# A change to a kernel

A Trainium2 kernel in Tile. Each change is traced through the code before it is run; then its result is given, and at the end why.

## The kernel

This version passes the check below. Parts that the changes do not touch are left out, as marked.

~~~python
import math
from contextlib import ExitStack
import concourse.bass as bass
import concourse.tile as tile
from concourse import mybir
from concourse.masks import make_identity
from concourse._compat import with_exitstack
F32 = mybir.dt.float32
F16 = mybir.dt.float16
BF16 = mybir.dt.bfloat16
I32 = mybir.dt.int32
AF = mybir.ActivationFunctionType
ALU = mybir.AluOpType
AX = mybir.AxisListType
PSUM = bass.MemoryType.PSUM
P = 128
PACK = 8
BITS = 4
MAXQ = 15
EPS = 1e-5
CB = 512
@with_exitstack
def general_block(
    ctx: ExitStack, tc, x, wqkv, bqkv, wo, bo, g_qw, g_sc, g_qz, g_idx, u_qw, u_sc, u_qz, u_idx,
    d_qw, d_sc, d_qz, d_idx, out, xt, ident,
):
    nc = tc.nc
    B, S, H = x.shape
    D = wo.shape[0]
    INTER = g_qw.shape[1]
    NTOK = B * S
    TB = 512
    NB = NTOK // TB
    TPB = TB // P
    KC = H // P
    FC = (INTER + P - 1) // P
    NCB = (INTER + CB - 1) // CB
    FPB = CB // P
    QT = S // P
    BPS = S // TB
    ISD = 1.0 / math.sqrt(D)
    def fw(fc):
        return min(P, INTER - fc * P)
    of = out.flatten_outer_dims()
    const = ctx.enter_context(tc.tile_pool(name="g_const", bufs=1))
    xnp = ctx.enter_context(tc.tile_pool(name="g_xnp", bufs=2))
    small = ctx.enter_context(tc.tile_pool(name="g_small", bufs=4))
    ps_mm = ctx.enter_context(tc.tile_pool(name="g_ps_mm", bufs=2, space=PSUM))
    ps_acc = ctx.enter_context(tc.tile_pool(name="g_ps_acc", bufs=2, space=PSUM))
    ps_tr = ctx.enter_context(tc.tile_pool(name="g_ps_tr", bufs=2, space=PSUM))
    wg = {}
    wu = {}
    for n in range(NCB):
        w = min(CB, INTER - n * CB)
        for kc in range(KC):
            wg[kc, n] = const.tile([P, w], F32, tag=f"wg{kc}_{n}", name=f"wg{kc}_{n}")
            wu[kc, n] = const.tile([P, w], F32, tag=f"wu{kc}_{n}", name=f"wu{kc}_{n}")
    wd = [const.tile([P, H], F32, tag=f"wd{fc}", name=f"wd{fc}") for fc in range(FC)]
    hG = [
        const.tile([P, min(4, FC - 4 * g), TB], F32, tag=f"hG{g}", name=f"hG{g}") for g in range((FC + 3) // 4)
    ]
    hT = [hG[fc // 4][:, fc % 4, :] for fc in range(FC)]
    wqkv_sb = const.tile([P, KC, 3 * D], F32, tag="wqkv", name="wqkv_sb")
    wo_sb = const.tile([P, H], F32, tag="wo", name="wo_sb")
    bo_sb = const.tile([P, H], F32, tag="bo", name="bo_sb")
    bqk_sb = const.tile([P, 2], F32, tag="bqk", name="bqk_sb")
    bv_sb = const.tile([P, D], F32, tag="bv", name="bv_sb")
    def norm_t(blk):
        mv = small.tile([P, TPB, 2], F32, tag="mv", name=f"mv_{blk}")
        for i in range(TPB):
            st = small.tile([P, 6], F32, tag="st", name=f"st_{blk}_{i}")
            nc.vector.bn_stats(st, xt[blk * TPB + i])
            nc.vector.bn_aggr(mv[:, i, :], st)
        ve = small.tile([P, TPB], F32, tag="ve", name=f"ve_{blk}")
        nc.vector.tensor_scalar(ve, mv[:, :, 1], EPS, None, ALU.add)
        sd = small.tile([P, TPB], F32, tag="sd", name=f"sd_{blk}")
        nc.scalar.activation(sd, ve, AF.Sqrt)
        r0 = small.tile([P, TPB], F32, tag="r0", name=f"r0_{blk}")
        nc.vector.reciprocal(r0, sd)
        t = small.tile([P, TPB], F32, tag="t", name=f"t_{blk}")
        nc.vector.tensor_mul(t, r0, r0)
        nc.vector.tensor_mul(t, t, ve)
        nc.vector.tensor_scalar(t, t, -0.5, 1.5, ALU.mult, ALU.add)
        r = small.tile([P, TPB], F32, tag="r", name=f"r_{blk}")
        nc.vector.tensor_mul(r, r0, t)
        xnT = xnp.tile([P, KC, TB], F32, tag="xnT", name=f"xnT_{blk}")
        for i in range(TPB):
            xn = xnp.tile([P, H], F32, tag="xn", name=f"xn_{blk}_{i}")
            nc.vector.tensor_scalar(
                xn, xt[blk * TPB + i], mv[:, i, 0:1], r[:, i : i + 1], ALU.subtract, ALU.mult
            )
            pt = ps_tr.tile([P, KC, P], F32, tag="tr", name=f"pt_{blk}_{i}")
            for kc in range(KC):
                nc.tensor.transpose(pt[:, kc, :], xn[:, kc * P : (kc + 1) * P], ident)
            nc.vector.tensor_copy(xnT[:, :, i * P : (i + 1) * P], pt)
        return xnT
    def gate_up(blk, xnT, dq=None):
        for fc in range(FC):
            w = fw(fc)
            n, c = fc // FPB, (fc % FPB) * P
            gu = ps_mm.tile([P, 2 * TB], F32, tag="mm", name=f"gu_{blk}_{fc}")
# ... lines 102 to 112 left out
            sg = xnp.tile([P, TB], F32, tag="sg", name=f"sg_{blk}_{fc}")
            nc.scalar.activation(sg[:w], gu[:w, 0:TB], AF.Silu)
            nc.vector.tensor_mul(hT[fc][:w], sg[:w], gu[:w, TB : 2 * TB])
    def down(blk, store):
        for i in range(TPB):
            t = blk * TPB + i
            po = ps_acc.tile([P, H], F32, tag="acc", name=f"po_{blk}_{i}")
# ... lines 120 to 131 left out
    GW = {"g": (0, g_sc, g_qz, g_idx), "u": (32, u_sc, u_qz, u_idx), "d": (64, d_sc, d_qz, d_idx)}
    NG = {k: v[1].shape[0] for k, v in GW.items()}
    NP = 64 + NG["d"]
    with tc.tile_pool(name="g_dqc", bufs=1) as dqc, tc.tile_pool(name="g_dqp", bufs=2) as dqp:
        s_all = dqc.tile([NP, INTER], F32, tag="s_all", name="s_all")
        z_all = dqc.tile([NP, INTER], BF16, tag="z_all", name="z_all")
        oh = dqc.tile([NP, INTER], F32, tag="oh", name="oh")
        ohb = dqc.tile([NP, INTER], BF16, tag="ohb", name="ohb")
        sh = dqc.tile([P, 1], I32, tag="sh", name="sh")
        with tc.tile_pool(name="g_prep", bufs=1) as prep:
            qz = prep.tile([NP, INTER // PACK], I32, tag="qz", name="qz")
            idx = prep.tile([NP, INTER], I32, tag="idx", name="idx")
            neg = prep.tile([NP, INTER], F32, tag="neg", name="neg")
            gno = prep.tile([NP, 1], I32, tag="gno", name="gno")
            gnf = prep.tile([NP, 1], F32, tag="gnf", name="gnf")
            ng = prep.tile([NP, 1], F32, tag="ng", name="ng")
            ng1 = prep.tile([NP, 1], F32, tag="ng1", name="ng1")
# ... lines 149 to 154 left out
            for p0, sc, zz, ix in GW.values():
                G, K = sc.shape[0], ix.shape[0]
# ... lines 157 to 176 left out
        def dequant(which, kc, c0, dest):
# ... lines 178 to 183 left out
            raw = dqp.tile([P, CB], I32, tag="raw", name=f"raw_{nm}", bufs=2)
# ... lines 185 to 190 left out
            q = dqp.tile([P, CB], I32, tag="q", name=f"q_{nm}", bufs=1)
# ... lines 192 to 194 left out
            ps = ps_tr.tile([P, CB], F32, tag="tr", name=f"ps_{nm}")
            pz = ps_acc.tile([P, CB], F32, tag="acc", name=f"pz_{nm}")
# ... lines 197 to 203 left out
            qd = dqp.tile([P, CB], F32, tag="qd", name=f"qd_{nm}", bufs=1)
            nc.vector.tensor_tensor(qd[:rows, :w], q[:rows, :w], pz[:rows, :w], ALU.subtract)
            nc.vector.tensor_tensor(dest[:rows], qd[:rows, :w], ps[:rows, :w], ALU.mult)
        def col_block(n):
            return [
                lambda which=which, kc=kc, wt=wt: dequant(which, kc, n * CB, wt[kc, n])
                for which, wt in (("g", wg), ("u", wu))
                for kc in range(KC)
            ]
# ... lines 213 to 221 left out
        for fc in range(FC):
            slots.setdefault(2 * fc + 1, []).append(lambda fc=fc: dequant("d", fc, 0, wd[fc]))
        def dq_slot(fc, half):
            for work in slots.get(2 * fc + half, []):
                work()
# ... lines 227 to 242 left out
    with tc.tile_pool(name="g_att", bufs=1) as att, tc.tile_pool(name="g_attp", bufs=2) as attp:
        for b in range(B):
            b0 = b * BPS
            qT, kT, v = [], [], []
            for j in range(BPS):
                xa = att_x[b0 + j]
                for nm, col, dst in (("q", 0, qT), ("k", 1, kT)):
                    pq = ps_acc.tile([P, TB], F32, tag="acc", name=f"p{nm}_{b}_{j}")
# ... lines 251 to 258 left out
                    tt = att.tile([P, TB], F32, tag=f"{nm}{j}", name=f"{nm}T_{b}_{j}")
                    nc.vector.tensor_scalar(tt, pq, bqk_sb[:, col : col + 1], None, ALU.add)
                    dst.append(tt)
                pv = ps_acc.tile([P, TPB, D], F32, tag="acc", name=f"pv_{b}_{j}")
# ... lines 263 to 271 left out
                vt = att.tile([P, TPB, D], F32, tag=f"v{j}", name=f"v_{b}_{j}")
# ... lines 273 to 275 left out
            def scores(i):
                sc = ps_mm.tile([P, S], F32, tag="mm", name=f"sc_{b}_{i}")
# ... lines 278 to 282 left out
                mx = small.tile([P, 1], F32, tag="mx", name=f"mx_{b}_{i}")
                nc.vector.tensor_reduce(mx, sc, AX.X, ALU.max)
                nmx = small.tile([P, 1], F32, tag="nmx", name=f"nmx_{b}_{i}")
                nc.vector.tensor_scalar(nmx, mx, -ISD, None, ALU.mult)
                pr = attp.tile([P, S], F32, tag="pr", name=f"pr_{b}_{i}")
                sm = small.tile([P, 1], F32, tag="sm", name=f"sm_{b}_{i}")
                nc.scalar.activation(pr, sc, AF.Exp, bias=nmx, scale=ISD, accum_out=sm)
                rs = small.tile([P, 1], F32, tag="rs", name=f"rs_{b}_{i}", bufs=QT)
# ... lines 291 to 294 left out
            def probs_t(i, pr):
                c = (i % TPB) * P
                for g in range(QT // 4):
                    pt = ps_tr.tile([P, 4, P], F32, tag="tr", name=f"ppt_{b}_{i}_{g}")
                    for kk in range(4):
                        kt = 4 * g + kk
                        nc.tensor.transpose(pt[:, kk, :], pr[:, kt * P : (kt + 1) * P], ident)
                    if g % 2:
                        nc.scalar.copy(hG[g][:, :, c : c + P], pt)
                    else:
                        nc.vector.tensor_copy(hG[g][:, :, c : c + P], pt)
            def attend(j, rss):
                po = ps_acc.tile([P, TB], F32, tag="acc", name=f"pav_{b}_{j}")
# ... lines 308 to 315 left out
                oT = attp.tile([P, TB], F32, tag="oT", name=f"oT_{b}_{j}")
                nc.vector.tensor_copy(oT, po)
                for i in range(TPB):
                    t = b * QT + j * TPB + i
                    pw = ps_acc.tile([P, H], F32, tag="acc", name=f"pw_{b}_{j}_{i}")
# ... lines 321 to 341 left out
SMIN, SMAX = 2.0**-14, 2.0**-6
XS = 2.0**10
HS = 2.0
QS = 2.0**4
WS = 2.0**10
OS = 2.0**-24
LNP = 14 * math.log(2.0)
class Fast:
    def __init__(self, tc, ins, out):
        self.tc, self.nc = tc, tc.nc
        (self.x, self.wqkv, self.bqkv, self.wo, self.bo, self.g_qw, self.g_sc, self.g_qz, self.g_idx,
         self.u_qw, self.u_sc, self.u_qz, self.u_idx, self.d_qw, self.d_sc, self.d_qz, self.d_idx) = ins
        self.out = out
        self.B, self.S, self.H = self.x.shape
        self.D = self.wo.shape[0]
        self.INTER = self.g_qw.shape[1]
        self.NTOK = self.B * self.S
        self.KC = self.H // P
        self.FC = (self.INTER + P - 1) // P
        self.GD = self.d_sc.shape[0]
        self.NU = self.NTOK // 512
        self.blocks = [(0, 128), (128, 128), (256, 256), (512, 512), (1024, self.INTER - 1024)]
    def hold(self, ins, anchor):
        if anchor is not None:
            self.tc.add_manual_dep(
                ins.ins, anchor.ins.name,
                mybir.DependencyInfo(mybir.DependencyClass.NoSync, mybir.DependencyReason.DATA),
                reason="order of issue",
            )
        return ins
    def fw(self, fc):
        return min(P, self.INTER - fc * P)
    def load_x(self, p, anchor=None):
        xf = self.x.flatten_outer_dims()
        ins = self.nc.sync.dma_start(
            self.xp[p], xf[2 * p * P : 2 * (p + 1) * P, :].rearrange("(t p) c -> p t c", p=P)
        )
        self.hold(ins, anchor)
    def before(self, const, ctx):
        nc, tc = self.nc, self.tc
        KC, FC, H, INTER, GD = self.KC, self.FC, self.H, self.INTER, self.GD
        FCP = FC * P
        xf = self.x.flatten_outer_dims()
        pre = ctx.enter_context(tc.tile_pool(name="pre", bufs=1))
        pps = ctx.enter_context(tc.tile_pool(name="pre_ps", bufs=1, space=PSUM))
        self.xp = [const.tile([P, 2, H], F32, tag=f"x{i}", name=f"x{i}") for i in range(self.NTOK // P // 2)]
        self.xt = [self.xp[i // 2][:, i % 2, :] for i in range(self.NTOK // P)]
        for i in range(4):
            eng = nc.sync if i % 2 == 0 else nc.scalar
            eng.dma_start(self.xt[i], xf[i * P : (i + 1) * P, :])
        flat = lambda s: s.rearrange("g c -> (g c)").rearrange("(p j) -> p j", p=P)
        ga = pre.tile([P, 2, KC], I32, name="ga")
        gd = pre.tile([32, INTER // 32], I32, name="gd")
        nc.gpsimd.dma_start(ga[:, 0, :], self.g_idx.rearrange("(p j) -> p j", p=P))
        nc.gpsimd.dma_start(ga[:, 1, :], self.u_idx.rearrange("(p j) -> p j", p=P))
        nc.gpsimd.dma_start(gd, self.d_idx.rearrange("(p j) -> p j", p=32))
        sc = pre.tile([P, 2, KC * INTER // P], F32, name="sc")
        nc.sync.dma_start(sc[:, 0, :], flat(self.g_sc))
        nc.sync.dma_start(sc[:, 1, :], flat(self.u_sc))
        nr = (GD - 1) * H // P
        self.sd = const.tile([P, 2, nr], F32, tag="sd", name="sd")
        for j in range(2):
            nc.sync.dma_start(self.sd[:, j, :], flat(self.d_sc[j : GD - 1 + j, :]))
        NP = 64 + GD
        self.gw = {"g": (0, KC), "u": (32, KC), "d": (64, GD)}
        self.raw0 = self.xp[7].bitcast(I32)
        self.s_all = [self.xp[5].rearrange("p t c -> p (t c)"), self.xp[6].rearrange("p t c -> p (t c)")]
        cut = self.s_all[0].shape[1]
        nc.vector.memset(self.s_all[1][:, INTER - cut : FCP - cut], SMAX)
        for kc in range(KC):
            self.load_raw([("g", kc, 0), ("u", kc, 0)], P, self.raw0[:, :, kc * P : (kc + 1) * P])
            if kc == 1:
                for k, s in (("g", self.g_sc), ("u", self.u_sc)):
                    p0, G = self.gw[k]
                    nc.sync.dma_start(self.s_all[0][p0 : p0 + G, :], s[:, :cut])
                    nc.sync.dma_start(self.s_all[1][p0 : p0 + G, : INTER - cut], s[:, cut:])
        self.ident = const.tile([P, P], F32, tag="ident", name="ident")
        make_identity(nc, self.ident)
        self.sh = const.tile([P, 1], I32, tag="sh", name="sh")
        nc.gpsimd.iota(self.sh, pattern=[[0, 1]], base=0, channel_multiplier=1)
        nc.vector.tensor_scalar(self.sh, self.sh, PACK - 1, 2, ALU.bitwise_and, ALU.logical_shift_left)
        self.qz = const.tile([NP, INTER // PACK], I32, tag="qz", name="qz")
        nc.vector.memset(self.qz, 0)
        for k, z in (("g", self.g_qz), ("u", self.u_qz), ("d", self.d_qz)):
            p0, G = self.gw[k]
            nc.gpsimd.dma_start(self.qz[p0 : p0 + G, : z.shape[1]], z)
        pl = pre.tile([P, 1], F32, name="pl")
        nc.vector.memset(pl, 0.0)
        nc.scalar.activation(pl, pl, AF.Silu)
        ea = pre.tile([P, 2, KC], I32, name="ea")
        ed = pre.tile([32, INTER // 32], I32, name="ed")
        nc.gpsimd.iota(ea, pattern=[[0, 2], [1, KC]], base=0, channel_multiplier=KC)
        nc.gpsimd.iota(ed, pattern=[[1, INTER // 32]], base=0, channel_multiplier=INTER // 32)
        nc.vector.tensor_scalar(ea, ea, 7, None, ALU.logical_shift_right)
        nc.vector.tensor_scalar(ed, ed, 7, None, ALU.logical_shift_right)
        bad = pre.tile([P, 6], F32, name="bad")
        nea = pre.tile([P, 2, KC], F32, name="nea")
        ned = pre.tile([32, INTER // 32], F32, name="ned")
        nc.vector.memset(bad, 0.0)
        nc.vector.tensor_tensor(nea, ga, ea, ALU.not_equal)
        nc.vector.tensor_tensor(ned, gd, ed, ALU.not_equal)
        nc.vector.tensor_reduce(bad[:, 0:1], nea, AX.XY, ALU.max)
        nc.vector.tensor_reduce(bad[:32, 1:2], ned, AX.X, ALU.max)
        lim = pre.tile([P, 4], F32, name="lim")
        for j, sv in enumerate((sc.rearrange("p j r -> p (j r)"), self.sd.rearrange("p j r -> p (j r)"))):
            sq = pre.tile([P, sv.shape[1]], F32, name=f"sq{j}")
            nc.vector.tensor_tensor(sq, sv, sv, ALU.mult)
            nc.vector.tensor_reduce(lim[:, j : j + 1], sq, AX.X, ALU.min)
            nc.vector.tensor_reduce(lim[:, 2 + j : 3 + j], sq, AX.X, ALU.max)
        nc.vector.tensor_scalar(bad[:, 2:4], lim[:, 0:2], SMIN * SMIN, None, ALU.is_lt)
        nc.vector.tensor_scalar(bad[:, 4:6], lim[:, 2:4], SMAX * SMAX, None, ALU.is_gt)
        b1 = pre.tile([P, 1], F32, name="b1")
        nc.vector.tensor_reduce(b1, bad, AX.X, ALU.max)
        ones = pre.tile([P, 1], F32, name="ones")
        nc.gpsimd.memset(ones, 1.0)
        pf = pps.tile([1, 1], F32, name="pf")
        nc.tensor.matmul(pf, b1, ones, start=True, stop=True)
        self.flag = const.tile([1, 1], I32, tag="flag", name="flag")
        nc.vector.tensor_copy(self.flag, pf)
        self.small = const
        self.mv0, self.y0 = self.norm_stats(0, "f0")
    def start(self, pool):
        nc = self.nc
        KC, FC, H, INTER, GD = self.KC, self.FC, self.H, self.INTER, self.GD
        mv, y = self.mv0, self.y0
        z, sel = self.zeros(pool)
        nb = pool.tile([P, 4], F32, name="nb")
        nc.vector.scalar_tensor_tensor(nb, mv[:, :, 0], -1.0, y, ALU.mult, ALU.mult)
        tr = [self.ps.tile([P, 512], F32, tag="gu", name=f"tr{kc}", bufs=4) for kc in range(KC)]
        for i in range(4):
            xn = self.ln.tile([P, H], F32, tag="xn", name=f"xn0_{i}")
            if i % 2:
                nc.vector.tensor_scalar(
                    xn, self.xt[i], mv[:, i, 0:1], y[:, i : i + 1], ALU.subtract, ALU.mult
                )
            else:
                nc.scalar.activation(
                    xn, self.xt[i], AF.Identity, bias=nb[:, i : i + 1], scale=y[:, i : i + 1]
                )
            for kc in range(KC):
                nc.tensor.transpose(
                    tr[kc][:, i * P : (i + 1) * P], xn[:, kc * P : (kc + 1) * P], self.ident
                )
        for kc in range(KC):
            nc.scalar.copy(self.xT0[:, kc, :], tr[kc])
            nc.vector.tensor_tensor(self.xT0[:, KC + kc, :], tr[kc], self.xT0[:, kc, :], ALU.subtract)
        pz = self.ps.tile([P, 2, 512], F32, tag="d", name="pz")
        for kc in range(KC):
            c = slice(kc * P, (kc + 1) * P)
            for j, p0 in enumerate((0, 32)):
                nc.tensor.matmul(
                    pz[:, j, c], sel[p0 : p0 + KC, kc, :], z[p0 : p0 + KC, 0:P],
                    start=(kc == 0), stop=True, skip_group_check=True,
                )
            q = pool.tile([P, 2, P], I32, tag="q", name=f"q0_{kc}", bufs=2)
            nc.vector.tensor_scalar(
                q, self.raw0[:, :, c], self.sh, MAXQ, ALU.logical_shift_right, ALU.bitwise_and
            )
            nc.vector.tensor_tensor(self.iw[kc, 0], q, pz[:, :, c], ALU.subtract)
        pst = self.ps.tile([P, 2, 512], F32, tag="d", name="pst")
        sT = pool.tile([P, 2, FC, KC], F32, name="sT")
        for h, p0 in ((0, 0), (1, 32)):
            for fc in range(FC):
                s, c = self.s_all[fc // 8], fc % 8 * P
                nc.tensor.transpose(
                    pst[:, h, fc * KC : (fc + 1) * KC], s[p0 : p0 + KC, c : c + P],
                    self.ident[p0 : p0 + KC, p0 : p0 + KC],
                )
            nc.vector.tensor_copy(
                sT[:, h], pst[:, h, 0 : FC * KC].rearrange("p (f k) -> p f k", k=KC)
            )
        nc.vector.reciprocal(self.rho, sT[:, :, :, 1:KC])
        nc.vector.tensor_tensor(self.rho, self.rho, sT[:, :, :, 0 : KC - 1], ALU.mult)
        nc.vector.tensor_scalar(self.sF[:, 0, :], sT[:, 0, :, KC - 1], 1.0 / XS, None, ALU.mult)
        nc.vector.tensor_scalar(self.sF[:, 1, :], sT[:, 1, :, KC - 1], HS / XS, None, ALU.mult)
        nr = (GD - 1) * H // P
        rr = pool.tile([P, nr], F32, name="rr")
        nc.vector.reciprocal(rr, self.sd[:, 1, :])
        nc.vector.tensor_tensor(rr, rr, self.sd[:, 0, :], ALU.mult)
        nc.sync.dma_start(self.rd_d, rr)
    def norm_stats(self, u, tag):
        nc = self.nc
        mv = self.small.tile([P, 4, 2], F32, tag="mv", name=f"mv_{tag}")
        for i in range(4):
            st = self.small.tile([P, 6], F32, tag="st", name=f"st_{tag}_{i}", bufs=2)
            nc.vector.bn_stats(st, self.xt[4 * u + i])
            nc.vector.bn_aggr(mv[:, i, :], st)
        ve = self.small.tile([P, 4], F32, tag="ve", name=f"ve_{tag}")
        nc.vector.tensor_scalar(ve, mv[:, :, 1], EPS, None, ALU.add)
        y = self.small.tile([P, 4], F32, tag="y", name=f"y_{tag}")
        yi = self.small.tile([P, 4], I32, tag="yi", name=f"yi_{tag}")
        t = self.small.tile([P, 4], F32, tag="t", name=f"t_{tag}")
        nc.vector.tensor_scalar(yi, ve.bitcast(I32), 1, None, ALU.logical_shift_right)
        nc.vector.tensor_scalar(y.bitcast(I32), yi, -1.0, float(0x5F3759DF), ALU.mult, ALU.add)
        nc.vector.tensor_scalar(ve, ve, -0.5, None, ALU.mult)
        for n in range(3):
            nc.vector.tensor_tensor(t, y, y, ALU.mult)
            nc.vector.tensor_tensor(t, t, ve, ALU.mult)
            nc.vector.scalar_tensor_tensor(y, t, 1.5, y, ALU.add, ALU.mult)
        nc.vector.tensor_scalar(y, y, XS, None, ALU.mult)
        return mv, y
    def norm_t(self, u, tag, xT):
        nc = self.nc
        mv, y = self.norm_stats(u, tag)
        for i in range(4):
            xn = self.ln.tile([P, self.H], F32, tag="xn", name=f"xn_{tag}_{i}")
            nc.vector.tensor_scalar(
                xn, self.xt[4 * u + i], mv[:, i, 0:1], y[:, i : i + 1], ALU.subtract, ALU.mult
            )
            hl = self.ln.tile([P, 2, self.H], F16, tag="hl", name=f"hl_{tag}_{i}")
            nc.scalar.copy(hl[:, 0, :], xn)
            nc.gpsimd.tensor_tensor(hl[:, 1, :], xn, hl[:, 0, :], ALU.subtract)
            nc.sync.dma_start(
                xT[:, :, i * P : (i + 1) * P], hl.rearrange("p a c -> p (a c)"), transpose=True
            )
    def zeros(self, pool):
        nc = self.nc
        KC, INTER, GD = self.KC, self.INTER, self.GD
        NP, W = 64 + GD, INTER // PACK
        z = pool.tile([NP, INTER], F16, name="z")
        zw = z.rearrange("g (c j) -> g j c", j=PACK)
        h = W // 2
        for c0 in (0, h):
            zi = self.f4.tile([NP, PACK, h], I32, tag="f4", name=f"zi_{c0}")
            for j in range(PACK):
                nc.vector.tensor_scalar(
                    zi[:, j, :], self.qz[:, c0 : c0 + h], BITS * j, MAXQ,
                    ALU.logical_shift_right, ALU.bitwise_and,
                )
            nc.scalar.activation(zw[:, :, c0 : c0 + h], zi, AF.Copy, bias=1.0)
        sel = pool.tile([32 + KC, KC, P], F16, name="sel")
        for k in ("g", "u"):
            p0, G = self.gw[k]
            nc.scalar.copy(
                sel[p0 : p0 + G],
                self.ident[p0 : p0 + G, p0 : p0 + G].unsqueeze(2).to_broadcast([G, G, P]),
            )
            nc.sync.dma_start(self.z_gu["gu".index(k)], z[p0 : p0 + G, :])
        p0, G = self.gw["d"]
        nc.sync.dma_start(self.z_d, z[p0 : p0 + G, : self.H])
        return z, sel
    def load_raw(self, parts, w, raw):
        nc = self.nc
        for j, (k, kc, c0) in enumerate(parts):
            qw = {"g": self.g_qw, "u": self.u_qw, "d": self.d_qw}[k]
            ncol = qw.shape[1]
            rows = min(P, qw.shape[0] * PACK - kc * P)
            nc.sync.dma_start(
                raw[:rows, j, :w],
                bass.AP(
                    tensor=qw.tensor,
                    offset=qw.offset + kc * (P // PACK) * ncol + c0,
                    ap=[[ncol, rows // PACK], [0, PACK], [1, w]],
                ),
            )
    def unpack(self, parts, w, dest, pool):
# ... lines 598 to 600 left out
        k, kc, c0 = parts[0]
        rows = min(P, {"d": self.INTER}.get(k, self.H) - kc * P)
        raw = pool.tile([P, 2, CB], I32, tag="raw", name=f"raw_{nm}", bufs=3)
        z = pool.tile([P, 2, CB], F16, tag="zb", name=f"zb_{nm}", bufs=3)
# ... lines 605 to 611 left out
        q = pool.tile([P, 2, CB], I32, tag="q", name=f"q_{nm}", bufs=2)
        q16 = pool.tile([P, 2, CB], F16, tag="q16", name=f"q16_{nm}", bufs=2)
        nc.vector.tensor_scalar(
            q[:rows, :n, :w], raw[:rows, :n, :w], self.sh[:rows], MAXQ,
            ALU.logical_shift_right, ALU.bitwise_and,
        )
        nc.scalar.copy(q16[:rows, :n, :w], q[:rows, :n, :w])
        return nc.vector.tensor_tensor(
            dest[:rows], q16[:rows, :n, :w], z[:rows, :n, :w], ALU.subtract
        )
    def after(self, ctx):
        nc, tc = self.nc, self.tc
        KC, FC, H, INTER, GD, D = self.KC, self.FC, self.H, self.INTER, self.GD, self.D
        base = ctx.enter_context(tc.tile_pool(name="base", bufs=1))
        self.small = ctx.enter_context(tc.tile_pool(name="small", bufs=2))
        self.ln = ctx.enter_context(tc.tile_pool(name="ln", bufs=2))
        self.ff = ctx.enter_context(tc.tile_pool(name="ff", bufs=3))
        self.f4 = ctx.enter_context(tc.tile_pool(name="f4", bufs=2))
        self.xTp = ctx.enter_context(tc.tile_pool(name="xTp", bufs=2))
        self.qkp = ctx.enter_context(tc.tile_pool(name="qkp", bufs=3))
        self.ps = ctx.enter_context(tc.tile_pool(name="ps", bufs=2, space=PSUM))
        NU = self.NU
        self.wq = base.tile([P, 2, KC, 3 * D], F16, tag="wq", name="wq")
        self.woh = base.tile([P, 2, H], F16, tag="woh", name="woh")
        self.bo_sb = base.tile([P, H], F32, tag="bo", name="bo_sb")
        self.bqk = base.tile([P, 2], F32, tag="bqk", name="bqk")
        self.bv = base.tile([P, D], F32, tag="bv", name="bv")
        self.scl = base.tile([P, 1], F32, tag="scl", name="scl")
        self.gam = base.tile([P, 1], F32, tag="gam", name="gam")
        self.sd9 = base.tile([P, H], F32, tag="sd9", name="sd9")
        iwd2 = [
            base.tile([P, min(2, FC - f), H], F16, tag=f"iwd{f}", name=f"iwd{f}")
# ... lines 644 to 647 left out
        self.iw = {}
        for n, (c0, w) in reversed(list(enumerate(self.blocks))):
            for kc in range(KC):
                self.iw[kc, n] = base.tile([P, 2, w], F16, tag=f"iw{kc}_{n}", name=f"iw{kc}_{n}")
        self.rho = base.tile([P, 2, FC, KC - 1], F32, tag="rho", name="rho")
        self.sF = base.tile([P, 2, FC], F32, tag="sF", name="sF")
        self.xT0 = base.tile([P, 2 * KC, 512], F16, tag="xT0", name="xT0")
        self.z_gu = self.dram.tile([2, KC, INTER], F16, name="z_gu")
        self.z_d = self.dram.tile([GD, H], F16, name="z_d")
        self.rd_d = self.dram.tile([P, (GD - 1) * H // P], F32, name="rd_d")
        self.rd = base.tile([P, GD - 1, H], F32, tag="rd", name="rd")
        xT = {("f", 0): self.xT0}
        def norm(k, u, t=None):
            t = t if t is not None else self.xTp.tile([P, 2 * KC, 512], F16, tag="xT", name=f"xT_{k}{u}")
            self.norm_t(u, f"{k}{u}", t)
            xT[k, u] = t
        rd_row = self.rd_d.rearrange("p j -> (p j)")
        def load_rd(g):
            nc.sync.dma_start(
                self.rd[:, g : g + 3, :].rearrange("p g c -> p (g c)"),
                rd_row[g * H : (g + 3) * H].partition_broadcast(P),
            )
        with tc.tile_pool(name="dq", bufs=1, side="right") as dq:
            self.start(dq)
            def dq_block(n):
                c0, w = self.blocks[n]
                for kc in range(KC):
                    self.last = self.unpack([("g", kc, c0), ("u", kc, c0)], w, self.iw[kc, n], dq)
            def dq_down(f):
                self.unpack([("d", fc, 0) for fc in range(f, min(f + 2, FC))], H, self.iwd2[f // 2], dq)
            def hook0(fc):
# ... lines 679 to 683 left out
                if fc == 1:
                    self.load_x(2, self.last)
                    self.load_x(3, self.last)
                    self.hold(
                        nc.sync.dma_start(self.sd9, self.d_sc[GD - 1, :].partition_broadcast(P)), self.last
                    )
                    nc.vector.tensor_scalar(self.sd9, self.sd9, 0.5 / HS, None, ALU.mult)
                if fc % 2 == 0 and fc + 2 < FC:
                    dq_down(fc + 2)
                if fc in (1, 4):
                    load_rd(fc + 2)
                if fc in (0, 1, 4):
                    dq_block({0: 2, 1: 3, 4: 4}[fc])
            self.ffn(0, xT["f", 0], "a", hook0)
            norm("f", 1)
        with tc.tile_pool(name="wp", bufs=1, side="right") as wp:
            self.load_x(4, self.last)
            self.load_x(5, self.last)
            self.load_x(6, self.last)
            self.load_x(7, self.last)
            wts = self.weights(wp)
            self.ffn(1, xT["f", 1], "a", lambda fc: next(wts) if fc in (1, 5, 7) else None)
            norm("f", 2)
        with tc.tile_pool(name="att", bufs=2, side="right") as self.att:
            self.ffn(2, xT["f", 2], "a")
            norm("f", 3)
            self.ffn(3, xT["f", 3], "a")
            norm("a", 0)
            self.qkv(0, xT["a", 0])
            norm("a", 1, self.xT0)
            self.qkv(1, xT["a", 1])
            norm("a", 2)
            S, A = self.scores, self.attend
# ... lines 717 to 741 left out
    def ffn(self, u, xT, ph, hook=None):
        nc = self.nc
        KC, FC, H, GD = self.KC, self.FC, self.H, self.GD
        pd = []
        for p in range(2):
            pd.append(self.ps.tile([P, 2, H], F32, tag="d", name=f"pd_{ph}{u}_{p}"))
        for fc in range(FC):
# ... lines 749 to 752 left out
            gu = [self.ps.tile([P, 512], F32, tag="gu", name=f"gu{h}_{nm}", bufs=4) for h in range(2)]
# ... lines 754 to 770 left out
            sg = self.ff.tile([P, 512], F32, tag="sg", name=f"sg_{nm}")
# ... lines 772 to 775 left out
            hh = self.ff.tile([P, 2, 512], F16, tag="hh", name=f"hh_{nm}")
# ... lines 777 to 797 left out
        of = self.out.flatten_outer_dims()
        for p in range(2):
            y = self.f4.tile([P, 2, H], F32, tag="f4", name=f"y_{ph}{u}_{p}")
# ... lines 801 to 807 left out
    def weights(self, wp):
        nc, tc = self.nc, self.tc
        KC, H, D = self.KC, self.H, self.D
# ... lines 811 to 813 left out
        w32 = wp.tile([P, KC, 3 * D], F32, name="w32")
        wo32 = wp.tile([P, H], F32, name="wo32")
        self.hold(nc.sync.dma_start(w32, self.wqkv.rearrange("(kc p) f -> p kc f", p=P)), self.last)
        self.hold(nc.sync.dma_start(wo32, self.wo), self.last)
        b3 = wp.tile([P, 3], F32, name="b3")
        self.hold(nc.sync.dma_start(b3, self.bqkv.rearrange("(t p) -> p t", p=P)), self.last)
        wf = w32.rearrange("p k f -> p (k f)")
        mm = wp.tile([P, 6], F32, name="mm")
# ... lines 822 to 828 left out
        mn = wp.tile([P, 6], F32, name="mn")
        nc.vector.tensor_scalar(mn, mm, -1.0, None, ALU.mult)
        nc.vector.tensor_tensor(mm, mm, mn, ALU.max)
        m2 = wp.tile([P, 2], F32, name="m2")
# ... lines 833 to 835 left out
        pm = self.ps.tile([P, 512], F32, tag="gu", name="pm", bufs=4)
        nc.tensor.transpose(pm[:2, 0:P], m2, self.ident)
        m1 = wp.tile([2, 1], F32, name="m1")
        nc.vector.tensor_reduce(m1, pm[:2, 0:P], AX.X, ALU.max)
        nc.vector.tensor_scalar(m1, m1, 2.0**-40, 2.0**40, ALU.max, ALU.min)
        pw = wp.tile([2, 2], F32, name="pw")
# ... lines 842 to 847 left out
        dg = wp.tile([2, 2, 2], F32, name="dg")
        for j in range(2):
            nc.vector.tensor_scalar(dg[:, j, :], self.ident[:2, :2], pw[:, j : j + 1], None, ALU.mult)
        on2 = wp.tile([2, P], F32, name="on2")
        nc.vector.memset(on2, 1.0)
        yield
        pn = self.ps.tile([P, 512], F32, tag="gu", name="pn", bufs=4)
        nc.tensor.matmul(pn[:, 0:4], on2, dg.rearrange("p a b -> p (a b)"), start=True, stop=True)
        ms = wp.tile([P, 4], F32, name="ms")
        nc.vector.tensor_copy(ms, pn[:, 0:4])
        inv = wp.tile([P, 2], F32, name="inv")
# ... lines 859 to 875 left out
    PARTS = ((0, 0), (0, 1), (1, 0))
    def qkv(self, u, xa):
        nc = self.nc
        KC, D = self.KC, self.D
        sq = QS / (XS * WS)
        qk = self.qkp.tile([P, 2, 2, 512], F16, tag="qk", name=f"qk_{u}")
        vv = self.qkp.tile([P, 2, 4, D], F16, tag="vv", name=f"vv_{u}", bufs=4)
# ... lines 883 to 885 left out
        for c in range(2):
            pq = self.ps.tile([P, 512], F32, tag="gu", name=f"pq_{u}_{c}", bufs=4)
# ... lines 888 to 896 left out
            t = self.ff.tile([P, 512], F32, tag="sg", name=f"tq_{u}_{c}")
# ... lines 898 to 900 left out
        pv = self.ps.tile([P, 4, D], F32, tag="gu", name=f"pv_{u}", bufs=4)
# ... lines 902 to 911 left out
        t = self.ff.tile([P, 4, D], F32, tag="sg", name=f"tv_{u}")
# ... lines 913 to 920 left out
    def scores(self, b, p):
        nc = self.nc
        S, QT = self.S, self.S // P
        pT = self.att.tile([P, 2 * QT, 2 * P], F16, tag="pT", name=f"pT_{b}_{p}", bufs=3)
# ... lines 925 to 927 left out
        for t in range(2):
            i = 2 * p + t
            qu = self.qk[2 * b + i // 4]
            sc = self.ps.tile([P, 2, 512], F32, tag="d", name=f"sc_{b}_{i}")
# ... lines 932 to 942 left out
            mx = self.small.tile([P, 1], F32, tag="mx", name=f"mx_{b}_{i}")
            nc.vector.tensor_reduce(mx, scf, AX.X, ALU.max)
            nmx = self.small.tile([P, 1], F32, tag="nmx", name=f"nmx_{b}_{i}")
            nc.vector.tensor_scalar(nmx, mx, self.scl, -1.0, ALU.mult, ALU.mult)
            nc.vector.tensor_scalar(nmx, nmx, LNP, None, ALU.add)
            pr = self.f4.tile([P, S], F32, tag="f4", name=f"pr_{b}_{i}")
            sm = self.small.tile([P, 1], F32, tag="sm", name=f"sm_{b}_{i}")
            nc.scalar.activation(pr, scf, AF.Exp, bias=nmx, scale=self.scl, accum_out=sm)
            rs = self.small.tile([P, 1], F32, tag="rs", name=f"rs_{b}_{i}", bufs=QT)
# ... lines 952 to 954 left out
            ph = self.att.tile([P, 2, S], F16, tag="ph", name=f"ph_{b}_{i}", bufs=2)
# ... lines 956 to 958 left out
    def attend(self, b, p):
        nc = self.nc
        QT = self.S // P
        pT = self.pT[b, p]
        po = self.ps.tile([P, 2 * P], F32, tag="gu", name=f"po_{b}_{p}", bufs=4)
# ... lines 964 to 972 left out
        oh = self.ff.tile([P, 2, 2 * P], F16, bufs=2, tag="oh", name=f"oh_{b}_{p}")
        nc.scalar.activation(oh[:, 0, :], po, AF.Copy, scale=OS)
        nc.vector.scalar_tensor_tensor(oh[:, 1, :], po, OS, oh[:, 0, :], ALU.mult, ALU.subtract)
        for t in range(2):
            i = 2 * p + t
            pw = self.ps.tile([P, self.H], F32, tag="gu", name=f"pw_{b}_{i}", bufs=4)
# ... lines 979 to 988 left out
def macaron_block(tc, *args):
    nc = tc.nc
    ins, out = args[:-1], args[-1]
    with tc.tile_pool(name="const", bufs=1) as const, tc.tile_pool(
        name="dram", bufs=1, space=bass.MemoryType.DRAM
    ) as dram:
        fast = Fast(tc, ins, out)
        fast.dram = dram
        with ExitStack() as ctx:
            fast.before(const, ctx)
        bad = nc.values_load(fast.flag, min_val=0, max_val=P)
        with tc.If(bad == 0) as cmp:
            with ExitStack() as ctx:
                fast.after(ctx)
        with cmp.Else():
            for p in range(2, len(fast.xp)):
                fast.load_x(p)
            general_block(tc, *args, fast.xt, fast.ident)
_INS = [
# ... lines 1008 to 1012 left out
_OUTS = [((2, 1024, 512), "float32")]
def kernel(**inputs):
    import numpy as _np
    import concourse.bacc as _bacc
    import concourse.tile as _tile
# ... lines 1018 to 1020 left out
    arrays, args = {}, []
    for name in _INS:
        a = _np.ascontiguousarray(inputs[name])
        arrays[f"in_{name}_dram"] = a
        args.append(nc.dram_tensor(f"in_{name}_dram", a.shape, _mybir.dt.from_np(a.dtype), kind="ExternalInput").ap())
    for i, (shape, dtype) in enumerate(_OUTS):
        dt = _mybir.dt.from_np(_np.dtype(dtype))
        args.append(nc.dram_tensor(f"out_{i}_dram", shape, dt, kind="ExternalOutput").ap())
# ... lines 1029 to 1034 left out
~~~

## The check

Each version is built for the chip and then run in the instruction-level simulator with its race detector on. The run must end, and the outputs must be finite and agree with the reference within bounds. A version can fail by a data race, a semaphore race, a deadlock, NaN or inf, wrong values, a read of memory that it has not written, or a refusal by the build. The simulator fills memory that was never written with NaN and refuses most reads of bytes that still belong to an earlier tile. Tile gives a tile its slot at its first write; tiles of one tag take their slots in the order in which the code first writes them, while other ready work may be reordered; a deadlock over slots is found when the kernel is built.

## Change 1, to the kernel above

~~~diff
--- before.py
+++ after.py
@@ -360,7 +360,7 @@
         self.FC = (self.INTER + P - 1) // P
         self.GD = self.d_sc.shape[0]
         self.NU = self.NTOK // 512
-        self.blocks = [(0, 128), (128, 128), (256, 256), (512, 512), (1024, self.INTER - 1024)]
+        self.blocks = [(0, 256), (256, 256), (512, 512), (1024, self.INTER - 1024)]
     def hold(self, ins, anchor):
         if anchor is not None:
             self.tc.add_manual_dep(
@@ -377,44 +377,34 @@
             self.xp[p], xf[2 * p * P : 2 * (p + 1) * P, :].rearrange("(t p) c -> p t c", p=P)
         )
         self.hold(ins, anchor)
-    def before(self, const, ctx):
+    def before(self, const):
         nc, tc = self.nc, self.tc
         KC, FC, H, INTER, GD = self.KC, self.FC, self.H, self.INTER, self.GD
         FCP = FC * P
         xf = self.x.flatten_outer_dims()
-        pre = ctx.enter_context(tc.tile_pool(name="pre", bufs=1))
-        pps = ctx.enter_context(tc.tile_pool(name="pre_ps", bufs=1, space=PSUM))
         self.xp = [const.tile([P, 2, H], F32, tag=f"x{i}", name=f"x{i}") for i in range(self.NTOK // P // 2)]
         self.xt = [self.xp[i // 2][:, i % 2, :] for i in range(self.NTOK // P)]
         for i in range(4):
             eng = nc.sync if i % 2 == 0 else nc.scalar
             eng.dma_start(self.xt[i], xf[i * P : (i + 1) * P, :])
-        flat = lambda s: s.rearrange("g c -> (g c)").rearrange("(p j) -> p j", p=P)
-        ga = pre.tile([P, 2, KC], I32, name="ga")
-        gd = pre.tile([32, INTER // 32], I32, name="gd")
-        nc.gpsimd.dma_start(ga[:, 0, :], self.g_idx.rearrange("(p j) -> p j", p=P))
-        nc.gpsimd.dma_start(ga[:, 1, :], self.u_idx.rearrange("(p j) -> p j", p=P))
-        nc.gpsimd.dma_start(gd, self.d_idx.rearrange("(p j) -> p j", p=32))
-        sc = pre.tile([P, 2, KC * INTER // P], F32, name="sc")
-        nc.sync.dma_start(sc[:, 0, :], flat(self.g_sc))
-        nc.sync.dma_start(sc[:, 1, :], flat(self.u_sc))
+        NP = 64 + GD
+        self.gw = {"g": (0, KC), "u": (32, KC), "d": (64, GD)}
+        W0 = self.blocks[0][1]
+        self.raw0 = [self.xp[6 + kc // 2].bitcast(I32)[:, :, kc % 2 * W0 : (kc % 2 + 1) * W0] for kc in range(KC)]
+        self.s_all = [self.xp[4].rearrange("p t c -> p (t c)"), self.xp[5].rearrange("p t c -> p (t c)")]
+        cut = self.s_all[0].shape[1]
+        nc.vector.memset(self.s_all[1][:, INTER - cut : FCP - cut], SMAX)
         nr = (GD - 1) * H // P
         self.sd = const.tile([P, 2, nr], F32, tag="sd", name="sd")
-        for j in range(2):
-            nc.sync.dma_start(self.sd[:, j, :], flat(self.d_sc[j : GD - 1 + j, :]))
-        NP = 64 + GD
-        self.gw = {"g": (0, KC), "u": (32, KC), "d": (64, GD)}
-        self.raw0 = self.xp[7].bitcast(I32)
-        self.s_all = [self.xp[5].rearrange("p t c -> p (t c)"), self.xp[6].rearrange("p t c -> p (t c)")]
-        cut = self.s_all[0].shape[1]
-        nc.vector.memset(self.s_all[1][:, INTER - cut : FCP - cut], SMAX)
         for kc in range(KC):
-            self.load_raw([("g", kc, 0), ("u", kc, 0)], P, self.raw0[:, :, kc * P : (kc + 1) * P])
+            self.load_raw([("g", kc, 0), ("u", kc, 0)], W0, self.raw0[kc])
             if kc == 1:
                 for k, s in (("g", self.g_sc), ("u", self.u_sc)):
                     p0, G = self.gw[k]
                     nc.sync.dma_start(self.s_all[0][p0 : p0 + G, :], s[:, :cut])
                     nc.sync.dma_start(self.s_all[1][p0 : p0 + G, : INTER - cut], s[:, cut:])
+        for j in range(2):
+            nc.sync.dma_start(self.sd[:, j, :], self.flat(self.d_sc[j : GD - 1 + j, :]))
         self.ident = const.tile([P, P], F32, tag="ident", name="ident")
         make_identity(nc, self.ident)
         self.sh = const.tile([P, 1], I32, tag="sh", name="sh")
@@ -425,9 +415,23 @@
         for k, z in (("g", self.g_qz), ("u", self.u_qz), ("d", self.d_qz)):
             p0, G = self.gw[k]
             nc.gpsimd.dma_start(self.qz[p0 : p0 + G, : z.shape[1]], z)
-        pl = pre.tile([P, 1], F32, name="pl")
+        pl = const.tile([P, 1], F32, tag="pl", name="pl")
         nc.vector.memset(pl, 0.0)
         nc.scalar.activation(pl, pl, AF.Silu)
+        self.mv0, self.y0 = self.norm_stats(0, "f0")
+    def flat(self, s):
+        return s.rearrange("g c -> (g c)").rearrange("(p j) -> p j", p=P)
+    def check(self, pre):
+        nc = self.nc
+        KC, INTER = self.KC, self.INTER
+        ga = pre.tile([P, 2, KC], I32, name="ga")
+        gd = pre.tile([32, INTER // 32], I32, name="gd")
+        nc.gpsimd.dma_start(ga[:, 0, :], self.g_idx.rearrange("(p j) -> p j", p=P))
+        nc.gpsimd.dma_start(ga[:, 1, :], self.u_idx.rearrange("(p j) -> p j", p=P))
+        nc.gpsimd.dma_start(gd, self.d_idx.rearrange("(p j) -> p j", p=32))
+        sc = pre.tile([P, 2, KC * INTER // P], F32, name="sc")
+        nc.sync.dma_start(sc[:, 0, :], self.flat(self.g_sc))
+        nc.sync.dma_start(sc[:, 1, :], self.flat(self.u_sc))
         ea = pre.tile([P, 2, KC], I32, name="ea")
         ed = pre.tile([32, INTER // 32], I32, name="ed")
         nc.gpsimd.iota(ea, pattern=[[0, 2], [1, KC]], base=0, channel_multiplier=KC)
@@ -454,20 +458,17 @@
         nc.vector.tensor_reduce(b1, bad, AX.X, ALU.max)
         ones = pre.tile([P, 1], F32, name="ones")
         nc.gpsimd.memset(ones, 1.0)
-        pf = pps.tile([1, 1], F32, name="pf")
-        nc.tensor.matmul(pf, b1, ones, start=True, stop=True)
-        self.flag = const.tile([1, 1], I32, tag="flag", name="flag")
-        nc.vector.tensor_copy(self.flag, pf)
-        self.small = const
-        self.mv0, self.y0 = self.norm_stats(0, "f0")
+        pf = self.ps.tile([P, 512], F32, tag="gu", name="pf", bufs=4)
+        nc.tensor.matmul(pf[:1, :1], b1, ones, start=True, stop=True)
+        nc.vector.tensor_copy(self.flag, pf[:1, :1])
     def start(self, pool):
         nc = self.nc
         KC, FC, H, INTER, GD = self.KC, self.FC, self.H, self.INTER, self.GD
         mv, y = self.mv0, self.y0
         z, sel = self.zeros(pool)
+        y0 = self.last_y
         nb = pool.tile([P, 4], F32, name="nb")
         nc.vector.scalar_tensor_tensor(nb, mv[:, :, 0], -1.0, y, ALU.mult, ALU.mult)
-        tr = [self.ps.tile([P, 512], F32, tag="gu", name=f"tr{kc}", bufs=4) for kc in range(KC)]
         for i in range(4):
             xn = self.ln.tile([P, H], F32, tag="xn", name=f"xn0_{i}")
             if i % 2:
@@ -478,37 +479,43 @@
                 nc.scalar.activation(
                     xn, self.xt[i], AF.Identity, bias=nb[:, i : i + 1], scale=y[:, i : i + 1]
                 )
+            tr = self.ps.tile([P, KC, P], F32, tag="gu", name=f"tr{i}", bufs=4)
             for kc in range(KC):
-                nc.tensor.transpose(
-                    tr[kc][:, i * P : (i + 1) * P], xn[:, kc * P : (kc + 1) * P], self.ident
+                nc.tensor.transpose(tr[:, kc, :], xn[:, kc * P : (kc + 1) * P], self.ident)
+            hi = self.xT0[:, 0:KC, i * P : (i + 1) * P]
+            nc.scalar.copy(hi, tr)
+            nc.vector.tensor_tensor(self.xT0[:, KC:, i * P : (i + 1) * P], tr, hi, ALU.subtract)
+        W0 = self.blocks[0][1]
+        for p in range(KC // 2):
+            pz = self.ps.tile([P, 2, 2, W0], F32, tag="d", name=f"pz{p}")
+            for kc in (2 * p, 2 * p + 1):
+                for j, p0 in enumerate((0, 32)):
+                    nc.tensor.matmul(
+                        pz[:, j, kc % 2, :], sel[p0 : p0 + KC, kc, :], z[p0 : p0 + KC, 0:W0],
+                        start=(kc % 2 == 0), stop=True, skip_group_check=True,
+                    )
+                q = pool.tile([P, 2, W0], I32, tag="q", name=f"q0_{kc}", bufs=2)
+                self.hold(
+                    nc.vector.tensor_scalar(
+                        q, self.raw0[kc], self.sh, MAXQ, ALU.logical_shift_right, ALU.bitwise_and
+                    ),
+                    y0,
                 )
-        for kc in range(KC):
-            nc.scalar.copy(self.xT0[:, kc, :], tr[kc])
-            nc.vector.tensor_tensor(self.xT0[:, KC + kc, :], tr[kc], self.xT0[:, kc, :], ALU.subtract)
-        pz = self.ps.tile([P, 2, 512], F32, tag="d", name="pz")
-        for kc in range(KC):
-            c = slice(kc * P, (kc + 1) * P)
-            for j, p0 in enumerate((0, 32)):
-                nc.tensor.matmul(
-                    pz[:, j, c], sel[p0 : p0 + KC, kc, :], z[p0 : p0 + KC, 0:P],
-                    start=(kc == 0), stop=True, skip_group_check=True,
-                )
-            q = pool.tile([P, 2, P], I32, tag="q", name=f"q0_{kc}", bufs=2)
-            nc.vector.tensor_scalar(
-                q, self.raw0[:, :, c], self.sh, MAXQ, ALU.logical_shift_right, ALU.bitwise_and
-            )
-            nc.vector.tensor_tensor(self.iw[kc, 0], q, pz[:, :, c], ALU.subtract)
-        pst = self.ps.tile([P, 2, 512], F32, tag="d", name="pst")
+                for c in (slice(0, P), slice(P, W0)):
+                    nc.vector.tensor_tensor(
+                        self.iw[kc, 0][:, :, c], q[:, :, c], pz[:, :, kc % 2, c], ALU.subtract
+                    )
+        pst = self.ps.tile([P, 512], F32, tag="gu", name="pst", bufs=4)
         sT = pool.tile([P, 2, FC, KC], F32, name="sT")
         for h, p0 in ((0, 0), (1, 32)):
             for fc in range(FC):
                 s, c = self.s_all[fc // 8], fc % 8 * P
                 nc.tensor.transpose(
-                    pst[:, h, fc * KC : (fc + 1) * KC], s[p0 : p0 + KC, c : c + P],
+                    pst[:, (h * FC + fc) * KC : (h * FC + fc + 1) * KC], s[p0 : p0 + KC, c : c + P],
                     self.ident[p0 : p0 + KC, p0 : p0 + KC],
                 )
             nc.vector.tensor_copy(
-                sT[:, h], pst[:, h, 0 : FC * KC].rearrange("p (f k) -> p f k", k=KC)
+                sT[:, h], pst[:, h * FC * KC : (h + 1) * FC * KC].rearrange("p (f k) -> p f k", k=KC)
             )
         nc.vector.reciprocal(self.rho, sT[:, :, :, 1:KC])
         nc.vector.tensor_tensor(self.rho, self.rho, sT[:, :, :, 0 : KC - 1], ALU.mult)
@@ -516,7 +523,7 @@
         nc.vector.tensor_scalar(self.sF[:, 1, :], sT[:, 1, :, KC - 1], HS / XS, None, ALU.mult)
         nr = (GD - 1) * H // P
         rr = pool.tile([P, nr], F32, name="rr")
-        nc.vector.reciprocal(rr, self.sd[:, 1, :])
+        self.hold(nc.vector.reciprocal(rr, self.sd[:, 1, :]), y0)
         nc.vector.tensor_tensor(rr, rr, self.sd[:, 0, :], ALU.mult)
         nc.sync.dma_start(self.rd_d, rr)
     def norm_stats(self, u, tag):
@@ -527,7 +534,7 @@
             nc.vector.bn_stats(st, self.xt[4 * u + i])
             nc.vector.bn_aggr(mv[:, i, :], st)
         ve = self.small.tile([P, 4], F32, tag="ve", name=f"ve_{tag}")
-        nc.vector.tensor_scalar(ve, mv[:, :, 1], EPS, None, ALU.add)
+        nc.vector.tensor_scalar(ve, mv[:, :, 1], EPS, 1.0 / (XS * XS), ALU.add, ALU.mult)
         y = self.small.tile([P, 4], F32, tag="y", name=f"y_{tag}")
         yi = self.small.tile([P, 4], I32, tag="yi", name=f"yi_{tag}")
         t = self.small.tile([P, 4], F32, tag="t", name=f"t_{tag}")
@@ -537,8 +544,7 @@
         for n in range(3):
             nc.vector.tensor_tensor(t, y, y, ALU.mult)
             nc.vector.tensor_tensor(t, t, ve, ALU.mult)
-            nc.vector.scalar_tensor_tensor(y, t, 1.5, y, ALU.add, ALU.mult)
-        nc.vector.tensor_scalar(y, y, XS, None, ALU.mult)
+            self.last_y = nc.vector.scalar_tensor_tensor(y, t, 1.5, y, ALU.add, ALU.mult)
         return mv, y
     def norm_t(self, u, tag, xT):
         nc = self.nc
@@ -619,10 +625,11 @@
         return nc.vector.tensor_tensor(
             dest[:rows], q16[:rows, :n, :w], z[:rows, :n, :w], ALU.subtract
         )
-    def after(self, ctx):
+    def run(self, const, ctx):
         nc, tc = self.nc, self.tc
         KC, FC, H, INTER, GD, D = self.KC, self.FC, self.H, self.INTER, self.GD, self.D
         base = ctx.enter_context(tc.tile_pool(name="base", bufs=1))
+        self.flag = const.tile([1, 1], I32, tag="flag", name="flag")
         self.small = ctx.enter_context(tc.tile_pool(name="small", bufs=2))
         self.ln = ctx.enter_context(tc.tile_pool(name="ln", bufs=2))
         self.ff = ctx.enter_context(tc.tile_pool(name="ff", bufs=3))
@@ -631,6 +638,7 @@
         self.qkp = ctx.enter_context(tc.tile_pool(name="qkp", bufs=3))
         self.ps = ctx.enter_context(tc.tile_pool(name="ps", bufs=2, space=PSUM))
         NU = self.NU
+        self.before(base)
         self.wq = base.tile([P, 2, KC, 3 * D], F16, tag="wq", name="wq")
         self.woh = base.tile([P, 2, H], F16, tag="woh", name="woh")
         self.bo_sb = base.tile([P, H], F32, tag="bo", name="bo_sb")
@@ -692,8 +700,8 @@
                     dq_down(fc + 2)
                 if fc in (1, 4):
                     load_rd(fc + 2)
-                if fc in (0, 1, 4):
-                    dq_block({0: 2, 1: 3, 4: 4}[fc])
+                if fc in (1, 4):
+                    dq_block({1: 2, 4: 3}[fc])
             self.ffn(0, xT["f", 0], "a", hook0)
             norm("f", 1)
         with tc.tile_pool(name="wp", bufs=1, side="right") as wp:
@@ -702,7 +710,12 @@
             self.load_x(6, self.last)
             self.load_x(7, self.last)
             wts = self.weights(wp)
-            self.ffn(1, xT["f", 1], "a", lambda fc: next(wts) if fc in (1, 5, 7) else None)
+            def hook1(fc):
+                if fc in (1, 5, 7):
+                    next(wts)
+                if fc == 9:
+                    self.check(wp)
+            self.ffn(1, xT["f", 1], "a", hook1)
             norm("f", 2)
         with tc.tile_pool(name="att", bufs=2, side="right") as self.att:
             self.ffn(2, xT["f", 2], "a")
@@ -995,15 +1008,16 @@
         fast = Fast(tc, ins, out)
         fast.dram = dram
         with ExitStack() as ctx:
-            fast.before(const, ctx)
+            fast.run(const, ctx)
         bad = nc.values_load(fast.flag, min_val=0, max_val=P)
-        with tc.If(bad == 0) as cmp:
-            with ExitStack() as ctx:
-                fast.after(ctx)
-        with cmp.Else():
-            for p in range(2, len(fast.xp)):
-                fast.load_x(p)
-            general_block(tc, *args, fast.xt, fast.ident)
+        with tc.If(bad > 0), tc.tile_pool(name="gen", bufs=1) as gen:
+            xf = ins[0].flatten_outer_dims()
+            xt = [gen.tile([P, fast.H], F32, tag=f"x{i}", name=f"gx{i}") for i in range(fast.NTOK // P)]
+            for i, t in enumerate(xt):
+                nc.sync.dma_start(t, xf[i * P : (i + 1) * P, :])
+            ident = gen.tile([P, P], F32, tag="ident", name="gident")
+            make_identity(nc, ident)
+            general_block(tc, *args, xt, ident)
 _INS = [
     "L0_attn_x", "L0_attn_Wqkv", "L0_attn_bqkv", "L0_attn_Wo", "L0_attn_bo",
     "L0_ffn_gate_qweight", "L0_ffn_gate_scales", "L0_ffn_gate_qzeros", "L0_ffn_gate_g_idx",
~~~

### Trace

1. Hunks in order.
- `blocks`: four column blocks, the first 256 wide.
- `before`: pools `pre`, `pps` go. `raw0[kc]` moves into `xp[6]`, `xp[7]`, `s_all` into `xp[4]`, `xp[5]`. The `sd` loads move down, `pl` moves, `norm_stats` uses pool `small`.
- `check`: the flag work moves here. `pf` becomes a tag `gu` tile.
- `start`: `tr` is one `[P, KC, P]` tile per `i`. `pz` is `[P, 2, 2, 256]`, tag `d`, twice. `pst` shrinks from `[P, 2, 512]` (tag `d`) to `[P, 512]` (tag `gu`). Two `hold`s on `y0` are added.
- `norm_stats`: `XS` is folded into `ve`.
- `run`: `flag` sits in `const`, `before(base)` runs inside.
- `hook0`: the block schedule becomes `{1: 2, 4: 3}`.
- `hook1`: calls `check(wp)` at `fc == 9`.
- `macaron_block`: the fast path always runs, the general path runs under `If(bad > 0)` with pool `gen`.

2. Constants. The output is (2, 1024, 512), so H=512, KC=4, NTOK=2048, eight `xp` tiles. `sd9` and `GD - 1` suggest groups 0..9, but `load_rd` settles less than that: the printed calls are g=3 and g=6, each three groups, giving GD-1=9 and GD=10. `hook1` needs `fc == 9`, so FC is at least 10. `general_block` and `fw` allow a short last chunk. The exact INTER is not printed. `pst` uses 2·FC·4 columns.

3. `raw0`. Each `xp` tile is `[P, 2, 512]`. kc=0 takes `xp[6]` columns 0:256, kc=1 columns 256:512, kc=2 and 3 the same in `xp[7]`. `load_raw(..., W0, self.raw0[kc])` writes `raw[:rows, j, :w]` with rows=128, w=256, both j: the whole slice. The later `load_x(4..7)` overwrite `xp[4..7]` after traced readers, a write-after-read that Tile records. `load_x(2)`, `load_x(3)` touch neither alias.

4. `s_all`. `cut`=1024. The transposes read `s[p0 : p0 + KC, c : c + P]`; for the last chunk the columns of `s_all[1]` are covered by the DMA up to `INTER - cut` and by the memset up to `FCP - cut`. Every byte read has a writer.

5. `norm_stats`. `ve` becomes (var+EPS)·2^-20, so its inverse root is 2^10·rsqrt(var+EPS), which equals the removed multiply by `XS`. The exponent shift is even, so the bit-trick seed keeps its relative error. `mv0`, `y0` now sit in `small` with two slots per tag; they are read in `start`, before `norm("f", 1)` takes the second slot.

6. `tr`. `[P, 4, 128]` fp32 is 2048 bytes, one bank. Four tiles use the four `gu` slots. `nc.scalar.copy(hi, tr)` writes `xT0[:, 0:4, i*128:(i+1)*128]`; the subtract reads `tr` and `hi`, so it follows the copy by a data dependency, with one PSUM input. All 8×512 entries of `xT0` are written over i=0..3.

7. `pz`. Per partition 2·2·256·4=4096 bytes, two banks; j=0 is the first bank, j=1 the second. The row tiles p0=0 and p0=32 therefore write different banks. Trip p=0, kc=0: `start=True` clears the bits and writes columns 0:256 of each bank. kc=1: `start=False` writes columns 256:512, bits clear, so it overwrites. p=1 repeats this in the second `d` slot. The subtracts cover columns 0:128 and 128:256 of `iw[kc, 0]`, shape `[P, 2, 256]`. `pd` in `ffn(0)` then takes both slots after these reads finish.

8. `pst`. The tile is `[P, 512]` fp32, 2048 bytes, one bank. The loop runs `for h, p0 in ((0, 0), (1, 32))`.
- h=0, fc=0: operands on partitions 0:4, output columns 0:4, all 128 PSUM partitions.
- h=0, fc=9: columns 36:40.
- h=1, fc=0: operands `s[32:36, ...]` and `ident[32:36, 32:36]`, output columns 4·FC : 4·FC + 4.
- h=1, fc=9: columns 4·FC + 36 : 4·FC + 40.

The row tile follows the operands' SBUF start partition, so h=0 is row tile 0 and h=1 is row tile 32. Before the change `pst[:, h, ...]` gave each its own bank. Now both write one bank on all four quadrants. The Trainium skill, "PSUM — Partial Sum Buffer", states that different row tiles may not write one bank at the same time, that software must synchronise them, and that such a pair raises the collision error at four or more fp32 columns; each transpose here writes four.

9. Does anything order h=1 behind h=0? Between two TensorE instructions Tile supplies queue order only. The Trainium skill, "TensorE: Matmul & The Clock Gate", states that matmuls start and end in program order but that those on different row groups run concurrently, so order does not prevent overlap. The candidate closer is `tensor_copy(sT[:, h], pst[:, h*FC*KC : (h+1)*FC*KC])`, traced between the two loops. It reads the bank after the h=0 transposes, and Tile serialises a same-bank pair on two engines within one tensor. So the copy for h=0 waits for all h=0 transposes to complete, and each h=1 transpose, a TensorE write to the bank that VectorE reads, waits for that copy. The chain h=0 writes, DVE read, h=1 writes carries semaphores, and the row tiles cannot overlap.

10. Block 1. The removed entry `0: 2` leaves blocks 2 and 3 at fc=1 and fc=4. Block 1 now spans columns 256:512, first needed at fc=2. Its `dq_block(1)` is not printed; the lines of `hook0` and `ffn` that decide this are left out. `z_gu` holds all INTER columns, and `raw` is 512 wide. Block 2 (512:1024) is needed at fc=4, block 3 at fc=8, both after their hooks.

11. `check`. It reads `self.sd`, written in `before` and alive in `base`. `ga`, `gd`, `sc` are loaded under these names first. `pf[:1, :1]` is written with `start=True` and alone is read. It holds one `gu` slot, released by the copy to `flag`; that copy depends only on DMAs, iotas and VectorE work, none waiting on a `gu` slot. `flag` lives in `const`, outside the stack.

12. Space. `pre` used to be closed before `after`; its tiles now join `wp`, about 1 KiB per partition (`sc`, `sq0`, `sq1` 288 bytes, small ones). PSUM in the fast path stays at 4+4 banks. In the `If`, the fast pools are closed; `gen` holds 16×2 KiB plus 512 bytes, replacing what `const` held, and the general pools take 4+2+2 banks. The full SBUF total cannot be formed from the printed lines.

13. Weighing. No fault is certain on the printed lines. The riskiest new access is the pair of row tiles writing the single bank of `pst`; the interposed `nc.vector.tensor_copy(sT[:, h], ...)` closes it, provided the same-bank serialisation applies to disjoint columns. A PSUM conflict there is the first alternative, a space refusal or the unseen block-1 schedule the next. The version is expected to pass.

Verdict before the run: it passes the check (chance of passing: 62 in 100).

### Result

The version passed the check.

## Why change 1 passed

A near version failed with a data race:

~~~text
PsumBankConflict: PSUM bank conflict (core 0): PE WRITE(pz0_264) and the earlier PE WRITE(pz0_264) both use PSUM bank 4, partitions 0-31, and nothing orders them: the earlier instruction is PE instruction #2 and engine PE is only synchronized with PE instructions through #0. PSUM collision: two Tensor Engine matmuls from different row tiles (stationary operands at SBUF partitions 0 and 32, tiling mode 32x128) write the same PSUM bank quadrant (partitions 0-127 and 0-127) without ordering. The PE array runs different row tiles of one tiling mode concurrently; on trn2 this is NRT error 1004 (PSUM_COLLISION) at 4 or more fp32 columns per matmul and silently wrong sums at 1-2 columns.
[cut]
~~~

From that version to this one:

~~~diff
--- before.py
+++ after.py
@@ -492,6 +492,6 @@
                 for j, p0 in enumerate((0, 32)):
                     nc.tensor.matmul(
-                        pz[:, kc % 2, j, :], sel[p0 : p0 + KC, kc, :], z[p0 : p0 + KC, 0:W0],
-                        start=(j == 0), stop=True, skip_group_check=True,
+                        pz[:, j, kc % 2, :], sel[p0 : p0 + KC, kc, :], z[p0 : p0 + KC, 0:W0],
+                        start=(kc % 2 == 0), stop=True, skip_group_check=True,
                     )
                 q = pool.tile([P, 2, W0], I32, tag="q", name=f"q0_{kc}", bufs=2)
@@ -504,5 +504,5 @@
                 for c in (slice(0, P), slice(P, W0)):
                     nc.vector.tensor_tensor(
-                        self.iw[kc, 0][:, :, c], q[:, :, c], pz[:, kc % 2, :, c], ALU.subtract
+                        self.iw[kc, 0][:, :, c], q[:, :, c], pz[:, :, kc % 2, c], ALU.subtract
                     )
         pst = self.ps.tile([P, 512], F32, tag="gu", name="pst", bufs=4)
~~~

The weakest place is `pz` in `start`. The inner loop `for j, p0 in enumerate((0, 32))` issues two matmuls back to back from row tiles 0 and 32, with no other engine between them.

The Trainium skill, "PSUM — Partial Sum Buffer", gives the rule: different row tiles may not write one bank at the same time, and software must synchronise them. The message states the same rule.

`pz` is `[P, 2, 2, W0]` fp32, 4096 bytes, so its first free index picks the bank. `pz[:, j, kc % 2, :]` gives each row tile its own bank, as `pz[:, j, c]` did in the original kernel. `start=(kc % 2 == 0)` clears each bank's bits once, so the second write overwrites its own columns.

The near version wrote `pz[:, kc % 2, j, :]`. Both row tiles then wrote 256 columns each into one bank, on partitions 0-127. This matches the message: two PE writes to `pz0_264`, bank 4, stationary operands at partitions 0 and 32. The pair is likely j=0 and j=1 of kc=0.

`pst` also takes both row tiles in one bank, but `tensor_copy(sT[:, h], ...)` stands between them and no conflict was reported. The chip was not run.

The trace in hindsight. The forecast was right. Step 7 decided it: j selects the bank of `pz`, so the row tiles stay apart. Step 13 ranked `pst` as the riskiest access, while the near version broke at `pz`.

Step 12 undercounts: "about 1 KiB per partition" is 1552 bytes at INTER=1280, since `gd`, `ed` and `ned` add 160 each. One tile of `pre`, `pl`, went to `base` and not to `wp`.

Step 11 is wrong that the copy to `flag` depends only on DMAs, iotas and VectorE work. The copy reads `pf`, so it waits for the TensorE matmul, which itself needs a `gu` slot and reads `ones` from `nc.gpsimd.memset`.

Step 2 inferred GD=10 without printed shapes. Step 9 assumed same-bank serialisation for disjoint columns. Step 10 rested on left-out lines of `hook0` and `ffn`.

The pass settles, for the simulator, the `pst` ordering, the block-1 schedule and the space. Nothing printed shows whether the body under `If(bad > 0)` was run.

To carry over. When a PSUM tile is reshaped or re-indexed and its matmuls take operands from different start partitions (0 and 32), compute the bank of each output in bytes. For two such writes of one tiling mode into the same bank quadrants, check that the index choosing the row tile also chooses the bank, or that a wait or an explicit drain separates the two writes.
